# A change to a kernel

A Trainium2 kernel in raw Bass. Each change is traced through the code before it is run; then its result is given, and at the end why.

## The inputs

From the reference program:

~~~python
kernel_name = 'mk_gnn_preln_d1_gnn_r8_7d2c9c'
~~~

The reference program's inputs, by name, type and shape:

~~~text
x: float32 [6250, 128]
src: int32 [100000]
dst: int32 [100000]
edge_type_8: int32 [100000]
node_type_8: int32 [6250]
L0_gnn_Wk: float32 [2, 8, 128, 128]
L0_gnn_Wq: float32 [2, 8, 128, 128]
L0_gnn_Wv: float32 [2, 8, 128, 128]
L0_gnn_Wa: float32 [2, 8, 128, 128]
L0_gnn_pri: float32 [2, 8, 8]
L0_gnn_Watt: float32 [2, 8, 8, 16, 16]
L0_gnn_Wmsg: float32 [2, 8, 8, 16, 16]
L0_gnn_skip: float32 [2, 8]
L0_gnn_ln_g: float32 [2, 128]
L0_gnn_ln_b: float32 [2, 128]
L0_gnn_Wff: float32 [128, 128]
L0_gnn_bff: float32 [128]
~~~

## The kernel

This version passes the check below. Parts that the changes do not touch are left out, as marked.

~~~python
import concourse.bass as bass
from concourse import mybir
from contextlib import ExitStack
F32 = mybir.dt.float32
BF16 = mybir.dt.bfloat16
I32 = mybir.dt.int32
ALU = mybir.AluOpType
ACT = mybir.ActivationFunctionType
AX = mybir.AxisListType
P = 128
N = 6250
E = 100000
D = 128
H = 8
HS = D // H
TN = 8
R = 8
L = 2
# ... lines 19 to 22 left out
G = 14
GH = G * H
B = 56
# ... lines 26 to 32 left out
BIG = 1e30
# ... lines 34 to 44 left out
def constants(nc, sb, sem, weights):
# ... lines 46 to 54 left out
    c["row"] = sb("row_iota", [P, P])
    c["before"] = sb("before", [P, P])
    c["ones"] = sb("ones", [P, P])
    c["tile_mask"] = sb("tile_mask", [GH, G])
    c["head_of_row"] = sb("head_of_row", [GH, H])
    c["head_of_feature"] = sb("head_of_feature", [H, D])
# ... lines 61 to 63 left out
    with nc.sbuf_tensor("iota_i", [P, P], I32) as iota_i, nc.Block() as block:
        @block.gpsimd
        def _(pool):
            g = nc.gpsimd
            g.memset(c["ones"][:, :], 1.0).then_inc(made, 1)
# ... lines 69 to 71 left out
            one = c["ones"]
            g.affine_select(out=c["ident"][:, :], in_=one[:, :], compare_op=ALU.is_equal, fill=0.0, base=0,
# ... lines 74 to 76 left out
            g.affine_select(out=c["head_of_feature"][:, :], in_=one[0:H, :], compare_op=ALU.is_ge, fill=0.0,
                            base=0, pattern=[[1, D]], channel_multiplier=-HS).then_inc(made, 1)
            g.affine_select(out=c["tile_mask"][:, :], in_=one[0:GH, 0:G], compare_op=ALU.is_ge, fill=0.0,
                            base=0, pattern=[[-H, G]], channel_multiplier=1).then_inc(made, 1)
# ... lines 81 to 83 left out
            g.affine_select(out=c["tile_mask"][:, :], in_=c["tile_mask"][:, :], compare_op=ALU.is_ge,
                            fill=0.0, base=H - 1, pattern=[[H, G]], channel_multiplier=-1).then_inc(made, 1)
        @block.vector
        def _(dve):
            dve.wait_ge(made, 9)
            nc.vector.tensor_copy(c["number"][:, :], c["number_i"][:, :]).then_inc(copied, 1)
            nc.vector.tensor_copy(c["row"][:, :], iota_i[:, :]).then_inc(copied, 1)
            nc.vector.tensor_copy(c["type_iota"][:, :], iota_i[:, 0:TN]).then_inc(copied, 1)
            nc.vector.tensor_reduce(c["head_of_row"][:, :],
                                    c["ident"][0:GH, 0:GH].rearrange("p (g h) -> p h g", h=H),
                                    axis=AX.X, op=ALU.add).then_inc(copied, 1)
    return c
def load_linears(engine, c, weights, l):
    if l < L:
        for n, name in enumerate(("Wk", "Wv", "Wq")):
# ... lines 99 to 101 left out
def edge_lists(nc, c, sem, x, ntype, dst, src, etype, edge_dst, edge_key, unsorted, tab, scratch, weights):
# ... lines 103 to 106 left out
    with ExitStack() as st:
        sb = lambda n, sh, d=F32: st.enter_context(nc.sbuf_tensor(n, sh, d))
        pb = lambda n, sh: st.enter_context(nc.psum_tensor(n, sh, F32))
# ... lines 110 to 115 left out
        ends_, size, tiles_, upto, shift_ = (sb(f"l_{n}", [P, TN]) for n in ("ends", "size", "tiles", "upto", "shift"))
# ... lines 117 to 126 left out
        with nc.Block() as block:
            @block.sync
            def _(sp):
# ... lines 130 to 146 left out
                sp.dma_start(scratch["q"][0:NP, :].rearrange("(p t) d -> p t d", t=NT), blank_q[:, :, :].to_broadcast([P, NT, D])).then_inc(s["stored"], 16)
                sp.wait_ge(s["stored"], 64)
            @block.vector
            def _(dve):
# ... lines 151 to 156 left out
                def per_kind(a):
                    return a[:, :].rearrange("p (k o) -> p k o", o=1).to_broadcast([P, TN, NT])
# ... lines 159 to 169 left out
                then(v.tensor_copy(tab["row_b"][:, :], c["row"][:, :]))
# ... lines 171 to 173 left out
                v.scalar_tensor_tensor(out=srcs[:, :], in0=srcs[:, :], scalar=float(R), in1=rels[:, :],
                                       op0=ALU.mult, op1=ALU.add).then_inc(s["keyed"], 1)
                dve.wait_ge(s["pe"], 1)
                then(v.tensor_copy(kind_of[:, :], ps_kind[:, 0:NT]))
                then(v.tensor_tensor(one_of[:, :, :], kind_of[:, :].rearrange("p (o t) -> p o t", o=1).to_broadcast([P, TN, NT]),
                                     per_kind(c["type_iota"]), ALU.is_equal))
# ... lines 180 to 190 left out
                then(v.tensor_tensor_scan(upto[:, :], tiles_[:, :], tiles_[:, :], 0.0, ALU.add, ALU.max))
                then(v.tensor_tensor(shift_[:, :], upto[:, :], tiles_[:, :], ALU.subtract))
                then(v.scalar_tensor_tensor(out=shift_[:, :], in0=shift_[:, :], scalar=float(P), in1=ends_[:, :], op0=ALU.mult, op1=ALU.subtract))
# ... lines 194 to 197 left out
                then(v.tensor_tensor(order["at"][:, :, :], order["at"][:, :, :], one_of[:, :, :], ALU.mult))
                then(v.reduce_sum(place[:, :], order["at"][:, :, :].rearrange("p k t -> p t k"), axis=AX.X))
                then(v.tensor_scalar(astray[:, :], kind_of[:, :], float(TN), AWAY, ALU.is_equal, ALU.mult))
# ... lines 201 to 206 left out
                then(v.tensor_tensor(tab["at_place"][:, :, :], tab["row_b"][:, :].rearrange("p (o e) -> p o e", o=1).to_broadcast([P, NT, P]),
                                     place_lo[:, :].rearrange("p (t o) -> p t o", o=1).to_broadcast([P, NT, P]), ALU.is_equal))
                then(v.tensor_tensor(tab["in_tile"][:, :, :], tab["row_b"][:, 0:TT].rearrange("p (o e) -> p o e", o=1).to_broadcast([P, NT, TT]),
                                     place_hi[:, :].rearrange("p (t o) -> p t o", o=1).to_broadcast([P, NT, TT]), ALU.is_equal))
                then(v.tensor_scalar(hi_of[:, :], c["row"][:, 0:NT], float(NOWHERE), None, ALU.subtract))
                then(v.tensor_scalar(lo_of[:, :], hi_of[:, :], 0.0, c["number"][:, 0:1], ALU.mult, ALU.add))
                for n, a in enumerate((hi_of, lo_of)):
                    then(v.tensor_tensor(numbers[:, :, n, :], tab["in_tile"][:, :, :],
                                         a[:, :].rearrange("p (t o) -> p t o", o=1).to_broadcast([P, NT, TT]), ALU.mult))
# ... lines 216 to 219 left out
                then(v.tensor_copy(tile_n[:, :], c["row"][:, 0:TT]))
                then(v.tensor_tensor(reached[:, :, :], tile_n[:, :].rearrange("p (t o) -> p t o", o=1).to_broadcast([P, TT, TN]),
                                     upto[:, :].rearrange("p (o k) -> p o k", o=1).to_broadcast([P, TT, TN]), ALU.is_ge))
# ... lines 223 to 225 left out
                then(v.tensor_tensor(tab["type"][:, :, :], kind[:, :].rearrange("p (t o) -> p t o", o=1).to_broadcast([P, TT, TN]),
                                     c["type_iota"][:, :].rearrange("p (o k) -> p o k", o=1).to_broadcast([P, TT, TN]), ALU.is_equal))
                dve.wait_ge(s["pe"], 3)
                then(v.tensor_scalar(id_f[:, :], ps_id[:, 0:TT], float(P), float(P * NOWHERE), ALU.mult, ALU.add))
# ... lines 230 to 234 left out
            def _(pe):
# ... lines 236 to 241 left out
                t.matmul(ps_all[:, 0:TN * NT], c["ones"][:, :], kinds, start=True, stop=True).then_inc(s["pe"], 1)
# ... lines 243 to 251 left out
            def _(act):
                act.wait_ge(s["filled"], 7 + 2 * L)
                with nc.allow_non_contiguous_dma(reason="small weights, once"):
                    for l in range(L):
                        for i, name in enumerate(("Watt", "Wmsg")):
                            for hd in range(H):
# ... lines 258 to 260 left out
                        for hd in range(H):
                            nc.scalar.dma_start(c["pri"][l][hd * HS:(hd + 1) * HS, :],
                                                weights["pri"][l, hd:hd + 1, :].to_broadcast([HS, R])).then_inc(c["relations_in"], 16)
                        nc.scalar.dma_start(c["skip"][l][:, :], weights["skip"][l:l + 1, :].to_broadcast([P, TN])).then_inc(c["relations_in"], 16)
# ... lines 265 to 270 left out
def edge_sort(nc, c, sem, edge_dst, edge_key, unsorted, slots):
    s = Signals(sem, "sort")
    C1, C2 = 10, 6
    with ExitStack() as st:
        sb = lambda n, sh, d=F32: st.enter_context(nc.sbuf_tensor(f"s_{n}", sh, d))
        dst, key = sb("dst", [P, T], I32), sb("key", [P, T], I32)
        dstf, number = sb("dstf", [P, T]), sb("number", [P, T])
        after, diag, same = sb("after", [P, P]), sb("diag", [P, P]), sb("same", [P, P])
        zero, count, run = sb("zero", [P, NT]), sb("count", [P, NT]), sb("run", [P, NT])
        col, rank, total, held, place = (sb(n, [P, 1]) for n in ("col", "rank", "total", "held", "place"))
# ... lines 281 to 289 left out
        with nc.Block() as block:
# ... lines 291 to 303 left out
            def _(dve):
                v = nc.vector
                def chain(at):
# ... lines 307 to 313 left out
                with where_unsorted(dve):
                    then = chain(0)
                    then(v.memset(zero[:, :], 0.0))
                    then(v.tensor_tensor(after[:, :], c["ones"][:, :], c["before"][:, :], ALU.subtract))
# ... lines 318 to 320 left out
                    with dve.Fori(0, T) as t:
                        dve.wait_ge(s["go"], t * 3 + 1)
                        then = chain(t * C1 + 4)
                        then(v.tensor_copy(col[:, :], dstf[:, bass.ds(t, 1)]))
                        then(v.tensor_copy(idx[:, :], dst[:, bass.ds(t, 1)]))
                        then(v.tensor_scalar(diag[:, :], c["ident"][:, :], col[:, 0:1], None, ALU.mult))
                        dve.wait_ge(s["pe"], t + 1)
                        then(v.tensor_scalar(same[:, :], ps[:, :], col[:, 0:1], None, ALU.is_equal))
                        then(v.reduce_sum(total[:, :], same[:, :], axis=AX.X))
                        then(v.tensor_tensor(same[:, :], same[:, :], after[:, :], ALU.mult))
                        then(v.reduce_sum(rank[:, :], same[:, :], axis=AX.X))
# ... lines 332 to 334 left out
                        then(v.tensor_tensor(total[:, :], total[:, :], held[:, :], ALU.add), wait=False)
                    then = chain(4 + T * C1)
# ... lines 337 to 341 left out
                    with dve.Fori(0, T) as t:
                        dve.wait_ge(s["go"], (t + T) * 3 + 2)
                        then = chain(t * C2 + (4 + T * C1 + 3))
# ... lines 345 to 353 left out
            def _(pe):
                with where_unsorted(pe):
                    with pe.Fori(0, T) as t:
                        pe.wait_ge(s["dv"], t * C1 + 7)
                        nc.tensor.matmul(ps[:, :], c["ones"][:, :], diag[:, :], start=True, stop=True).then_inc(s["pe"], 1)
                    pe.wait_ge(s["dv"], 4 + T * C1 + 1)
                    nc.tensor.matmul(ps1[:, :], c["before"][:, :], run[:, NT - 1:NT], start=True, stop=True).then_inc(s["pe"], 1)
            @block.gpsimd
            def _(pool):
# ... lines 363 to 366 left out
                with where_unsorted(pool):
                    pool.wait_ge(s["slots"], 16)
                    ready()
                    with pool.Fori(0, T) as t:
# ... lines 371 to 375 left out
                        g.indirect_dma_start(out=slots[:, :], out_offset=at(idx), in_=total[:, :], in_offset=None).then_inc(s["put"], 16)
# ... lines 377 to 394 left out
def edge_tables(nc, c, sem, x, edge_dst, edge_key, tab, scratch):
    s = Signals(sem, "tables")
    with ExitStack() as st:
        sb = lambda n, sh, d=F32: st.enter_context(nc.sbuf_tensor(n, sh, d))
# ... lines 399 to 413 left out
        has, pre, tot, run, num, cf = (sb(f"e_{n}", [P, NT]) for n in ("has", "pre", "tot", "run", "num", "cf"))
# ... lines 415 to 427 left out
        with nc.Block() as block:
            @block.sync
            def _(sp):
# ... lines 431 to 447 left out
                for to, of in ((tab["new"], scratch["new"]), (tab["pass"], scratch["pas"])):
                    sp.dma_start(to[:, :], of.rearrange("(p w) -> p w", p=1).to_broadcast([H, T])).then_inc(s["rows_in"], 16)
                rank_d = scratch["rank16"][0:EP].rearrange("(b g o e) -> g o b e", g=G, e=P, o=1)
                for g in range(G):
                    sp.dma_start(tab["ranks"][g * H:(g + 1) * H, :, :], rank_d[g].to_broadcast([H, B, P])).then_inc(s["lrb_in"], 16)
# ... lines 453 to 460 left out
            def _(dve):
# ... lines 462 to 483 left out
                then(v.tensor_tensor(r3, c3, c3[:, :, 0:1].to_broadcast([Q, K7, P]), ALU.subtract))
                then(v.tensor_scalar(new_f[:, :], s3[:, :, 0], -BIG, None, ALU.mult))
                v.tensor_copy(rank_b[:, :], rank[:, :]).then_inc(s["rank16"], 1)
                did(v.scalar_tensor_tensor(out=pas_f[:, :], in0=r3[:, :, P - 1], scalar=-BIG, in1=new_f[:, :],
                                           op0=ALU.mult, op1=ALU.add))
                did(v.tensor_scalar(trash[:, :], c["row"][:, 0:TT], float(P), float(NP), ALU.mult, ALU.add))
                then(v.tensor_copy(row_of[:, :, :], c["row"][:, :].rearrange("p (r o) -> p r o", o=1).to_broadcast([P, P, G])))
# ... lines 491 to 496 left out
                def hots(b, u, i):
                    if i is not None:
                        dve.wait_ge(s["counted"], b - HOTS + 1)
                    v.tensor_tensor(hot_lo[u][:, :, :], row_of[:, :, :],
                                    lo_t[:, bass.ds(b * G, G)].rearrange("p (o g) -> p o g", o=1).to_broadcast([P, P, G]),
                                    ALU.is_equal).then_inc(s["hot"], 1)
                    v.tensor_tensor(hot_hi[u][:, :, :], row_of[:, 0:NT, :],
                                    hi_t[:, bass.ds(b * G, G)].rearrange("p (o g) -> p o g", o=1).to_broadcast([P, NT, G]),
                                    ALU.is_equal).then_inc(s["hot"], 1)
# ... lines 506 to 511 left out
                then(v.tensor_scalar(has[:, :], ps_h[:, :], 1.0, None, ALU.min))
# ... lines 513 to 523 left out
                then(v.tensor_tensor(pre[:, :], pre[:, :], has[:, :], ALU.mult))
# ... lines 525 to 530 left out
                for k, a in enumerate((slot_hi, slot_lo)):
                    v.tensor_tensor(slots[:, :, k, :], tab["in_tile"][:, :, :],
                                    a[:, :].rearrange("p (t o) -> p t o", o=1).to_broadcast([P, NT, TT]), ALU.mult).then_inc(s["slots"], 1)
                dve.wait_ge(s["pe"], 6)
                then(v.tensor_scalar(slot_f[:, :], ps_slot[:, 0:TT], float(P), float(P * NOWHERE), ALU.mult, ALU.add))
                then(v.tensor_tensor(slot_f[:, :], slot_f[:, :], ps_slot[:, TT:2 * TT], ALU.add))
                did(v.tensor_tensor(tab["slot"][:, :], slot_f[:, :], trash[:, :], ALU.min))
                then(v.tensor_scalar(away_f[:, :], ps_slot[:, 0:TT], 0.0, AWAY, ALU.is_ge, ALU.mult))
                then(v.scalar_tensor_tensor(out=sum_f[:, :], in0=ps_slot[:, TT:2 * TT], scalar=float(NT), in1=away_f[:, :], op0=ALU.mult, op1=ALU.add))
# ... lines 540 to 543 left out
            def _(act):
                act.wait_ge(s["pe"], 3)
                nc.scalar.activation(tiles_of(lo_t[:, :]), ps_t[1][:, 0:K7, 0:Q], ACT.Copy).then_inc(s["lows"], 1)
                act.wait_ge(s["rank_ps"], 1)
                nc.scalar.activation(tiles_of(tab["rank"][:, :]), ps_t[1][:, 0:K7, 0:Q], ACT.Copy).then_inc(s["rank_t"], 1)
            @block.tensor
            def _(pe):
# ... lines 551 to 553 left out
                for i, a in enumerate((keyf, lo, hi)):
# ... lines 555 to 564 left out
                def count(b, u):
                    pe.wait_ge(s["hot"], b * 2 + 2)
# ... lines 567 to 574 left out
                t.matmul(ps_s[:, 64:64 + NT], c["before"][:, :], has[:, :], start=True, stop=True)
                t.matmul(ps_s[:, 128:128 + NT], c["ones"][:, :], has[:, :], start=True, stop=True).then_inc(s["pe"], 1)
# ... lines 577 to 596 left out
def node_stage(nc, c, s, own, spent, l, tab, scratch, acc, weights, out):
    first, last = l == 0, l == L
# ... lines 599 to 605 left out
        before = l if signals is not ag_in else l - 1
        return 16 * (before * len(range(at % turns, TT, turns)) + times)
    with ExitStack() as st:
        sb = lambda n, sh, d=F32: st.enter_context(nc.sbuf_tensor(f"n{l}_{n}", sh, d))
        pb = lambda n, sh: st.enter_context(nc.psum_tensor(f"n{l}_{n}", sh, F32))
# ... lines 611 to 616 left out
        if first:
            off = sb("off", [P, TT])
        xr = tab["x"] if first else sb("xr", [P, TT, D]) if last else None
        if not first:
# ... lines 621 to 646 left out
        with nc.Block(no_gpsimd_drain=True) as block:
            @block.sync
            def _(sp):
# ... lines 650 to 652 left out
                if not first:
# ... lines 654 to 658 left out
                if last:
                    load(gain_in[:, :], weights["ln_g"][l - 2:l - 1, :].to_broadcast([P, D]), s["w_small"])
                    load(shift_in[:, :], weights["ln_b"][l - 2:l - 1, :].to_broadcast([P, D]), s["w_small"])
                    load(bff[:, :], weights["bff"].rearrange("(o d) -> o d", o=1).to_broadcast([P, D]), s["w_small"])
# ... lines 663 to 665 left out
            def _(dve):
                v = nc.vector
                regs = [[dve.alloc_register(f"dve_kind{l}_{u}{k}") for k in range(4)] for u in range(3)]
                if not first:
# ... lines 670 to 674 left out
                    v.tensor_tensor(by_type[:, :, :], tab["type"][:, :, :],
                                    gates[:, :].rearrange("p (o t) -> p o t", o=1).to_broadcast([P, TT, TN]), ALU.mult).then_inc(s["by_type"], 1)
# ... lines 677 to 681 left out
                if not last:
                    dve.wait_ge(c["relations_in"], 16 * 3 * (H + 1) * L)
                    v.tensor_scalar(pri[:, :], pri[:, :], float(HS) ** -0.5, None, ALU.mult).then_inc(s["pri"], 1)
                    dve.wait_ge(s["pri"], 1)
                    v.tensor_tensor(bd[0][:, :, :], bd[0][:, :, :],
                                    pri[:, :].rearrange("p (r o) -> p r o", o=1).to_broadcast([P, R, 2 * HS]),
                                    ALU.mult).then_inc(s["built"], 1)
                def kind(i, ahead):
                    four = regs[i // 4 % 3]
                    if ahead and i % 4 == 0:
                        dve.reg_load(four, tab["tile_type"][0:1, i:i + 4])
                    return dve.snap(four[i % 4], min_val=0, max_val=TN - 1)
                def weights_of(i):
                    k = kind(i, first)
# ... lines 696 to 707 left out
                def residual(i):
                    v.tensor_tensor(h[:, i, :], h[:, i, :], gain_in[:, :], ALU.mult).then_inc(s["h_gain"], 1)
# ... lines 710 to 717 left out
                def mix(i):
                    u = i % 2
                    dve.wait_ge(s["differ"], i + 1)
                    v.scalar_tensor_tensor(out=h[:, i, :], in0=act_out[u][:, :], scalar=al[:, i:i + 1], in1=h[:, i, :],
                                           op0=ALU.mult, op1=ALU.add).then_inc(s["mix"], 1)
                def statistics(i):
                    u = i % 2
                    if not first:
# ... lines 726 to 728 left out
                    v.bn_stats(stats[u][:, :], xr[:, i, 0:D] if first else h[:, i, :]).then_inc(s["stats"], 1)
# ... lines 730 to 732 left out
                def variances(k):
                    four = slice(4 * k, 4 * k + 4)
                    dve.wait_ge(s["mean_var"], 4 * k + 4)
                    v.tensor_scalar(var[:, four], mean_var[:, four, 1], EPS, None, ALU.add).then_inc(s["var"], 1)
                def inverses(k):
                    four = slice(4 * k, 4 * k + 4)
                    dve.wait_ge(s["root"], k + 1)
                    v.reciprocal(rstd[:, four], var[:, four]).then_inc(s["rstd"], 1)
                    if first:
                        dve.wait_ge(s["rstd"], k + 1)
                        v.scalar_tensor_tensor(out=off[:, four], in0=mean_var[:, four, 0], scalar=-1.0, in1=rstd[:, four],
                                               op0=ALU.mult, op1=ALU.mult).then_inc(s["off"], 1)
                def normalise(i):
                    dve.wait_ge(s["rstd"], i // 4 + 1)
                    v.tensor_scalar(h[:, i, :], h[:, i, :], mean_var[:, i, 0:1], rstd[:, i:i + 1],
                                    ALU.subtract, ALU.mult).then_inc(s["norm"], 1)
                def flags(k):
                    part = slice(k * B // 4, (k + 1) * B // 4)
                    of, ranks = tab["seam"][:, part, :], tab["ranks"][:, part, :]
# ... lines 752 to 754 left out
                    v.tensor_scalar(of[:, :, 1:P], of[:, :, 1:P], -BIG, None, ALU.mult).then_inc(s["flag_ends"], 1)
# ... lines 756 to 774 left out
                def step(i):
                    if last and real(i):
                        result(i)
                    if real(i + 10) and not first:
# ... lines 779 to 783 left out
                    if real(i + 8) and not first:
# ... lines 785 to 790 left out
                    if first and i in FLAG_STEPS:
                        flags(FLAG_STEPS.index(i))
                    if real(i + 8) and not first:
# ... lines 794 to 796 left out
                    if real(i + 3) and not first:
# ... lines 798 to 806 left out
            def _(act):
                a = nc.scalar
                if not first:
                    for k in range(1, GROUPS, 2):
                        n = min(ABOUT, NT - k * ABOUT)
                        act.wait_ge(s["sums_t"], k + 1)
                        a.activation(agg[:, k * ABOUT:k * ABOUT + n, :].rearrange("p g d -> p (g d)"), wide[:, k % 4, 0:n * D], ACT.Copy).then_inc(s["agg_a"], 1)
                    a.activation(gates[:, :], skip[:, :], ACT.Sigmoid).then_inc(s["gates"], 1)
                def sums_turned(i):
# ... lines 816 to 818 left out
                    a.activation(ag_t[i % 2][:, :], ps_ag[:, 0:P], ACT.Copy).then_inc(s["ag_t"], 1)
# ... lines 820 to 824 left out
                def root(k):
                    four = slice(4 * k, 4 * k + 4)
                    act.wait_ge(s["var"], k + 1)
                    a.activation(var[:, four], var[:, four], ACT.Sqrt).then_inc(s["root"], 1)
                def normed(i):
                    act.wait_ge(s["off"], i // 4 + 1)
                    a.activation(h[:, i, :], xr[:, i, 0:D], ACT.Relu, bias=off[:, i:i + 1], scale=rstd[:, i:i + 1]).then_inc(s["norm"], 1)
                def rows_turned(i):
# ... lines 833 to 835 left out
                    if first:
                        ins = a.activation(ht[i % 2][:, :], ps_turn[:, 0:P], ACT.Copy)
                    else:
                        ins = a.activation(ht[i % 2][:, :], ps_turn[:, 0:P], ACT.Identity, bias=shift[:, 0:1], scale=gain[:, 0:1])
                    ins.then_inc(s["ht"], 1)
                def rows_out(i, q):
# ... lines 842 to 845 left out
                    a.activation(kv[i % KV][:, :, :, q * 32:(q + 1) * 32].rearrange("p r a f -> p a r f"),
                                 wide[:, q, :].rearrange("p (a r f) -> p a r f", a=2, r=R), ACT.Copy).then_inc(s["kv_a"], 1)
                def projected(i):
# ... lines 849 to 851 left out
                    a.activation(kv_t[i % 2][:, :, :], pairs(ps_out), ACT.Copy).then_inc(s["kv_t"], 1)
                def queries_out(i):
# ... lines 854 to 856 left out
                    a.activation(q_sb[i % NQ][:, :], ps_out[:, 2 * P:3 * P], ACT.Copy).then_inc(s["q_sb"], 1)
                def step(i):
# ... lines 859 to 868 left out
                    if real(i + 3) and first:
                        normed(i + 3)
                    if real(i + 9) and not first:
                        silu(i + 9)
                    if real(i + 10) and not first:
# ... lines 874 to 876 left out
            def _(pe):
                t = nc.tensor
                if not first:
# ... lines 880 to 912 left out
                def relate(i):
                    pe.wait_ge(s["kv_t"], i + 1)
                    if i == 0:
                        pe.wait_ge(s["built"], 1)
                        if not first:
# ... lines 918 to 933 left out
                def step(i):
# ... lines 935 to 938 left out
                    if real(i + 9) and not first:
# ... lines 940 to 942 left out
                    if real(i + 10) and not first:
# ... lines 944 to 948 left out
            def _(pool):
# ... lines 950 to 962 left out
                    pool.wait_ge(s["kv_v"], 2 * i + 2)
                    g.indirect_dma_start(out=scratch["kv"].rearrange("(n r) d -> n (r d)", r=R), out_offset=at(tab["id"], i),
                                         in_=kv[i % KV][:, :, :, :].rearrange("p r a d -> p (r a d)"), in_offset=None,
                                         bounds_check=N - 1, oob_is_err=False).then_inc(kv_put[i % KV], 16)
                def put_out(i):
                    pool.wait_ge(s["y"], i + 1)
                    g.indirect_dma_start(out=out[:, :], out_offset=at(tab["id"], i), in_=y[i % NQ][:, :], in_offset=None,
                                         bounds_check=N - 1, oob_is_err=False).then_inc(q_put[i % NQ], 16)
                if not first:
                    for i in range(AG - 1):
                        gather(i)
                def step(i):
                    if real(i + 9 + AG) and not first:
                        gather(i + 9 + AG)
                    if real(i):
                        if last:
                            put_out(i)
                        else:
                            put_kv(i)
                    if real(i + 1) and not last:
                        put_q(i + 1)
                over(step)
                for u in range(NQ):
                    pool.wait_ge(q_put[u], count(q_put, u, len(range(u, TT, NQ))))
                if not last:
                    for u in range(KV):
                        pool.wait_ge(kv_put[u], count(kv_put, u, len(range(u, TT, KV))))
FOUR = 4
BANKS = 3
EDGE_TILES = -(-E // P)
SIZES = (G,) * (B - 1) + (EDGE_TILES - (B - 1) * G,)
BATCHES = len(SIZES)
FIRST = tuple(sum(SIZES[:b]) for b in range(BATCHES + 1))
FOURS = tuple(tuple(range(g, min(g + FOUR, n)) for g in range(0, n, FOUR)) for n in SIZES)
GROUP = tuple(sum(len(fours) for fours in FOURS[:b]) for b in range(BATCHES + 1))
UNTIL = tuple(FIRST[b] + four[-1] + 1 for b in range(BATCHES) for four in FOURS[b])
def edge_stage(nc, c, s, rows_in, spent, l, tab, scratch, acc, weights):
    q_in = [s[f"q_in{u}"] for u in range(2)]
    ranks_in = [s[f"ranks_in{u}"] for u in range(2)]
    EARLY = 8
    with ExitStack() as st:
        sb = lambda n, sh, d=F32: st.enter_context(nc.sbuf_tensor(f"g{l}_{n}", sh, d))
        pb = lambda n, sh: st.enter_context(nc.psum_tensor(f"g{l}_{n}", sh, F32))
        rows = [sb(f"rows{j}", [P, G, 2 * D]) for j in range(U)]
        qw = [sb(f"qw{u}", [P, G, D]) for u in range(2)]
        rank_row = sb("rank_row", [P, G * P], BF16)
        hot_t = [sb(f"hot_t{u}", [P, G, P]) for u in range(2)]
        hot = [sb(f"hot{u}", [P, G, P]) for u in range(2)]
        score = sb("score", [P, G, H])
        top, shifted, exp_t, total, alpha = (sb(n, [GH, P]) for n in ("top", "shifted", "exp_t", "total", "alpha"))
        ends = sb("ends", [GH, 4, G])
        tops, sums_of = sb("tops", [H, T + 1]), sb("sums_of", [H, T + 1])
# ... lines 1015 to 1021 stand in the diff
        ps_q = [pb(f"ps_q{u}", [P, FOUR, D]) for u in range(BANKS)]
        ps_sum = [pb(f"ps_sum{u}", [P, FOUR, P]) for u in range(BANKS)]
        ps_a, ps_b = pb("ps_a", [P, 512]), pb("ps_b", [P, 512])
# ... lines 1025 to 1031 stand in the diff
                body(b)
        def in_flight(b):
            return tuple(b - n if 0 <= b - n < BATCHES else None for n in range(3))
        def loaded(b, late):
            return 16 * sum(max(n - EARLY, 0) if late else min(n, EARLY) for n in SIZES[b % U:b + 1:U])
        def windows(engine, regs, b, g):
            if g == 0:
                at, n = FIRST[b] // G * NB, SIZES[b]
                engine.reg_load(regs[0:n], tab["w0"][0:1, at:at + n])
            return engine.snap(regs[g], min_val=0, max_val=N)
        with nc.Block(no_gpsimd_drain=True) as block:
            @block.sync
            def _(sp):
                spent.clear(sp)
                regs = [sp.alloc_register(f"sp_window{l}_{k}") for k in range(G)]
                def ranks(b):
                    of = scratch["rank16"][FIRST[b] * P:FIRST[b + 1] * P].rearrange("(o w) -> o w", o=1)
                    sp.dma_start(rank_row[:, 0:SIZES[b] * P], of.to_broadcast([P, SIZES[b] * P])).then_inc(ranks_in[b % 2], 16)
                def batch(b):
                    if b >= 2:
                        sp.wait_ge(s["spread"], GROUP[b - 1])
                    for g in range(SIZES[b]):
                        w = windows(sp, regs, b, g)
                        sp.dma_start(qw[b % 2][:, g, :], scratch["q"][bass.ds(w, P), :]).then_inc(q_in[b % 2], 16)
                    if b + 1 < BATCHES:
                        sp.wait_ge(s["hot_t"], b + 1)
                        ranks(b + 1)
                ranks(0)
                load_linears(sp, c, weights, l + 1)
                over(batch, 0)
                sp.wait_ge(c["w_in"], 16 * (3 + 4 * min(l + 1, L - 1) + (l + 1) // L))
            @block.gpsimd
            def _(pool):
                g_ = nc.gpsimd
                def batch(b):
                    for g in range(SIZES[b]):
                        if g % FOUR == 0 and b >= U:
                            pool.wait_ge(s["sums"], GROUP[b - U] + g // FOUR + 1)
                        at = FIRST[b] + g
                        g_.indirect_dma_start(out=rows[b % U][:, g, :], out_offset=None, in_=scratch["kv"][:, :],
                                              in_offset=bass.IndirectOffsetOnAxis(ap=tab["key"][:, at:at + 1], axis=0)).then_inc(rows_in[2 * (b % U) + (g >= EARLY)], 16)
                over(batch, 0)
            @block.vector
            def _(dve):
                v = nc.vector
                def one_hot(b):
                    n = SIZES[b]
                    dve.wait_ge(ranks_in[b % 2], 16 * (b // 2 + 1))
                    if b >= 2:
                        dve.wait_ge(s["spread"], GROUP[b - 1])
                    v.tensor_tensor(hot_t[b % 2][:, 0:n, :].rearrange("p g e -> p (g e)"), rank_row[:, 0:n * P], number_ps.to_broadcast([P, n * P]),
                                    ALU.is_equal).then_inc(s["hot_t"], 1)
                def one_hot_by_edge(b):
                    at, n = FIRST[b], SIZES[b]
# ... lines 1086 to 1092 stand in the diff
                        dve.wait_ge(rows_in[2 * (b % U)], loaded(b, False))
                    if k * FOUR == EARLY:
                        dve.wait_ge(rows_in[2 * (b % U) + 1], loaded(b, True))
                    half = rows[b % U][:, four[0]:four[-1] + 1, 0:D]
                    dve.wait_ge(s["spread"], GROUP[b] + k + 1)
                    v.tensor_tensor(half, half, ps_q[(GROUP[b] + k) % BANKS][:, 0:len(four), :], ALU.mult).then_inc(s["prod"], 1)
                def scores(b):
                    n = SIZES[b]
                    dve.wait_ge(s["prod"], GROUP[b + 1])
                    v.reduce_sum(score[:, 0:n, :], rows[b % U][:, 0:n, 0:D].rearrange("p g (h d) -> p g h d", h=H),
                                 axis=AX.X).then_inc(s["score"], 1)
                def of_tiles(a, rows_):
                    return c["tile_mask"][0:rows_, :].rearrange("p (o g) -> p o g", o=1).to_broadcast([rows_, 2, G]), \
                        a[0:rows_, 0:P:P - 1].rearrange("p (a o) -> p a o", o=1).to_broadcast([rows_, 2, G])
# ... lines 1107 to 1116 stand in the diff
                    v.tensor_tensor(ends[0:m, 0:2, :], mask, two, ALU.mult).then_inc(s["ends"], 1)
# ... lines 1118 to 1126 stand in the diff
                    v.reciprocal(inverse[0:m, :], total[0:m, :]).then_inc(s["chain"], 1)
                    dve.wait_ge(s["chain"], b * CHAIN + 5)
                    v.tensor_tensor(alpha[0:m, :], exp_t[0:m, :], inverse[0:m, :], ALU.mult).then_inc(s["alpha"], 1)
                def joined_tops(b):
                    at, n = FIRST[b], SIZES[b]
                    dve.wait_ge(s["ends_ps"], b + 1)
                    v.tensor_tensor_scan(tops[:, at + 1:at + 1 + n], tab["pass"][:, at:at + n], last_top[:, 0:n],
                                         tops[:, at:at + 1], ALU.add, ALU.max).then_inc(s["chain"], 1)
                    dve.wait_ge(s["chain"], b * CHAIN + 6)
                    v.tensor_tensor(before[:, 0:n], tops[:, at:at + n], tab["new"][:, at:at + n], ALU.add).then_inc(s["chain"], 1)
                    dve.wait_ge(s["chain"], b * CHAIN + 7)
                    v.tensor_tensor(joint[:, 0:n], before[:, 0:n], first_top[:, 0:n], ALU.max).then_inc(s["chain"], 1)
                    dve.wait_ge(s["chain"], b * CHAIN + 8)
                    v.tensor_tensor(below[:, 1, 0:n], first_top[:, 0:n], joint[:, 0:n], ALU.subtract).then_inc(s["below"], 1)
                    v.tensor_tensor(below[:, 0, 0:n], before[:, 0:n], joint[:, 0:n], ALU.subtract).then_inc(s["below"], 1)
                def joined_sums(b):
                    at, n = FIRST[b], SIZES[b]
                    dve.wait_ge(s["grown"], b + 1)
                    v.scalar_tensor_tensor(out=coeff[:, 0:n], in0=tab["pass"][:, at:at + n], scalar=0.0, in1=grown[:, 0, 0:n], op0=ALU.is_equal, op1=ALU.mult).then_inc(s["chain"], 1)
                    v.scalar_tensor_tensor(out=add[:, 0:n], in0=tab["pass"][:, at:at + n], scalar=0.0, in1=grown[:, 1, 0:n], op0=ALU.is_lt, op1=ALU.max).then_inc(s["chain"], 1)
                    v.tensor_tensor(part[:, 1, 0:n], grown[:, 1, 0:n], first_sum[:, 0:n], ALU.mult).then_inc(s["chain"], 1)
                    dve.wait_ge(s["chain"], b * CHAIN + 10)
                    v.tensor_tensor(add[:, 0:n], add[:, 0:n], last_sum[:, 0:n], ALU.mult).then_inc(s["chain"], 1)
                    dve.wait_ge(s["chain"], b * CHAIN + 12)
                    v.tensor_tensor_scan(sums_of[:, at + 1:at + 1 + n], coeff[:, 0:n], add[:, 0:n], sums_of[:, at:at + 1],
                                         ALU.mult, ALU.add).then_inc(s["chain"], 1)
                    dve.wait_ge(s["chain"], b * CHAIN + 13)
                    v.tensor_tensor(part[:, 0, 0:n], grown[:, 0, 0:n], sums_of[:, at:at + n], ALU.mult).then_inc(s["chain"], 1)
                    dve.wait_ge(s["chain"], b * CHAIN + 14)
                    v.tensor_tensor(whole[:, 0:n], part[:, 0, 0:n], part[:, 1, 0:n], ALU.add).then_inc(s["chain"], 1)
                    dve.wait_ge(s["chain"], b * CHAIN + 15)
                    v.reciprocal(whole[:, 0:n], whole[:, 0:n]).then_inc(s["chain"], 1)
# ... lines 1159 to 1172 stand in the diff
                    half = rows[b % U][:, 0:n, D:2 * D].rearrange("p g (h d) -> p g h d", h=H)
                    v.tensor_tensor(half, half, alpha_ps[:, 0:n * H].rearrange("p (g h o) -> p g h o", h=H, o=1).to_broadcast([P, n, H, HS]),
                                    ALU.mult).then_inc(s["message"], 1)
                def step(b):
                    new, mid, old = in_flight(b)
                    has = lambda batch, k: batch is not None and k < len(FOURS[batch])
                    if has(new, 0):
                        products(new, 0)
# ... lines 1181 to 1196 stand in the diff
                        joined_sums(mid)
                    if has(new, 2):
# ... lines 1199 to 1215 stand in the diff
            def _(act):
                a = nc.scalar
# ... lines 1218 to 1229 stand in the diff
                        if tile > 0:
                            act.wait_ge(s["joined"], tile)
# ... lines 1232 to 1243 stand in the diff
                    if mid is not None:
                        act.wait_ge(s["shifted"], mid + 1)
                        a.activation(exp_t[0:SIZES[mid] * H, :], shifted[0:SIZES[mid] * H, :], ACT.Exp).then_inc(s["exp_t"], 1)
                    if has(old, 0):
                        means(old, 0)
                    if has(old, 1):
                        means(old, 1)
                    if mid is not None:
                        act.wait_ge(s["below"], 2 * mid + 2)
                        a.activation(grown[:, :, 0:SIZES[mid]], below[:, :, 0:SIZES[mid]], ACT.Exp).then_inc(s["grown"], 1)
                    if has(old, 2):
                        means(old, 2)
                    if mid is not None:
                        act.wait_ge(s["scale_ps"], mid + 1)
                        a.activation(scale[mid % 2][:, :, 0:SIZES[mid]], scale_ps[:, 0:2 * SIZES[mid]].rearrange("p (a g) -> p a g", a=2), ACT.Copy).then_inc(s["scale_sb"], 1)
                    if has(old, 3):
                        means(old, 3)
                    if new is not None:
                        flags(new)
                over(step, 2)
                act.wait_ge(s["joined"], EDGE_TILES)
            @block.tensor
            def _(pe):
                t = nc.tensor
                def sums(b, k):
                    q = GROUP[b] + k
                    if k == 0:
                        pe.wait_ge(s["message"], b + 1)
                        pe.wait_ge(s["hot"], b + 1)
                    if q >= BANKS:
                        pe.wait_ge(s["joined"], UNTIL[q - BANKS])
                    for n, g in enumerate(FOURS[b][k]):
                        ins = t.matmul(ps_sum[q % BANKS][:, n, :], rows[b % U][:, g, D:2 * D], hot[b % 2][:, g, :], start=True, stop=True)
                    ins.then_inc(s["sums"], 1)
                def spread(b, k):
                    q = GROUP[b] + k
                    if k == 0:
                        pe.wait_ge(q_in[b % 2], 16 * sum(SIZES[b % 2:b + 1:2]))
                        pe.wait_ge(s["hot_t"], b + 1)
                    if q >= BANKS:
                        pe.wait_ge(s["prod"], q - BANKS + 1)
                    for n, g in enumerate(FOURS[b][k]):
                        ins = t.matmul(ps_q[q % BANKS][:, n, :], hot_t[b % 2][:, g, :], qw[b % 2][:, g, :], start=True, stop=True)
                    ins.then_inc(s["spread"], 1)
                def step(b):
                    new, mid, old = in_flight(b)
                    has = lambda batch, k: batch is not None and k < len(FOURS[batch])
                    if has(new, 0):
                        spread(new, 0)
                    if mid is not None:
                        m = SIZES[mid] * H
                        pe.wait_ge(s["score"], mid + 1)
                        t.transpose(score_t[0:m, :], score[:, 0:SIZES[mid], :].rearrange("p g h -> p (g h)"), c["ident"][:, :]).then_inc(s["score_t"], 1)
                    if has(new, 1):
                        spread(new, 1)
                    if has(old, 0):
                        sums(old, 0)
                    if has(new, 2):
                        spread(new, 2)
                    if has(old, 1):
                        sums(old, 1)
                    if mid is not None:
# ... lines 1306 to 1308 left out
                        t.transpose(alpha_ps[:, 0:m], alpha[0:m, :], c["ident"][0:m, 0:m]).then_inc(s["alpha_ps"], 1)
                    if has(new, 3):
                        spread(new, 3)
                    if has(old, 2):
                        sums(old, 2)
                    if has(old, 3):
                        sums(old, 3)
                    if mid is not None:
                        pe.wait_ge(s["share"], mid + 1)
                        t.matmul(scale_ps[:, 0:2 * SIZES[mid]], c["head_of_feature"][:, :], share[:, :, 0:SIZES[mid]], start=True, stop=True).then_inc(s["scale_ps"], 1)
                over(step, 2)
CHAIN = 16
def gnn(nc: bass.Bass, x, src, dst, edge_type_8, node_type_8, Wk, Wq, Wv, Wa, pri, Watt, Wmsg, skip, ln_g, ln_b,
# ... lines 1322 to 1329 left out
    with ExitStack() as st:
        sb = lambda n, s, d=F32: st.enter_context(nc.sbuf_tensor(n, s, d))
        sem = lambda n: st.enter_context(nc.semaphore(n))
        c = constants(nc, sb, sem, weights)
        tab = dict(key=sb("edge_key_sb", [P, T + U * G], I32), tile_type=sb("tile_type", [1, TT], I32),
                   seam=sb("seam_flags", [GH, B, P + 1], BF16),
                   w0=sb("window_starts_sb", [1, B * NB], I32), new=sb("tile_new_sb", [H, T], BF16),
                   id=sb("node_id", [P, TT], I32), slot=sb("node_slot", [P, TT], I32), sum_row=sb("node_sum_row", [P, TT], I32), type=sb("node_type", [P, TT, TN], BF16))
        tab["pass"] = sb("tile_pass_sb", [H, T], BF16)
# ... lines 1339 to 1343 left out
        tab["ranks"] = early.enter_context(nc.sbuf_tensor("tile_ranks", [GH, B, P], BF16))
# ... lines 1345 to 1379 left out
~~~

## The check

Each version is built for the chip and then run in the instruction-level simulator with its race detector on. The run must end, and the outputs must be finite and agree with the reference within bounds. A version can fail by a data race, a semaphore race, a deadlock, NaN or inf, wrong values, a read of memory that it has not written, or a refusal by the build. The simulator fills memory that was never written with NaN and refuses most reads of bytes that still belong to an earlier tile.

## Change 1, to the kernel above

~~~diff
--- before.py
+++ after.py
@@ -1015,7 +1015,6 @@
         before, joint, coeff, add = (sb(n, [H, G]) for n in ("before", "joint", "coeff", "add"))
         below, grown, part, share = (sb(n, [H, 2, G]) for n in ("below", "grown", "part", "share"))
         whole = sb("whole", [H, G])
-        seam = sb("seam", [GH, P + 1], BF16)
         same = sb("same", [GH, P + 1], BF16)
         scale = [sb(f"scale{u}", [P, 2, G]) for u in range(2)]
         gained = [sb(f"gained{u}", [P, FOUR]) for u in range(BANKS)]
@@ -1025,7 +1024,7 @@
         score_t, ends_ps = ps_a[0:GH, 0:P], ps_a[0:H, P:P + 4 * G]
         fwd, upto, number_ps = ps_a[0:GH, 2 * P:3 * P], ps_a[0:GH, 3 * P:4 * P], ps_a[:, 2 * P - 1:2 * P]
         inverse = fwd
-        alpha_ps, scale_ps = ps_b[:, 0:GH], ps_b[:, P:P + 2 * G]
+        alpha_ps, scale_ps, row_ps = ps_b[:, 0:GH], ps_b[:, P:P + 2 * G], ps_b[:, 2 * P:3 * P]
         first_top, last_top, first_sum, last_sum = (ends_ps[:, n * G:(n + 1) * G] for n in range(4))
         def over(body, more):
             for b in range(BATCHES + more):
@@ -1086,7 +1085,7 @@
                     if b >= 2:
                         dve.wait_ge(s["sums"], GROUP[b - 1])
                     v.tensor_tensor(hot[b % 2][:, 0:n, :], tab["rank"][:, at:at + n].rearrange("p (g o) -> p g o", o=1).to_broadcast([P, n, P]),
-                                    c["row"][:, :].rearrange("p (o r) -> p o r", o=1).to_broadcast([P, n, P]), ALU.is_equal).then_inc(s["hot"], 1)
+                                    row_ps.rearrange("p (o r) -> p o r", o=1).to_broadcast([P, n, P]), ALU.is_equal).then_inc(s["hot"], 1)
                 def products(b, k):
                     four = FOURS[b][k]
                     if k == 0:
@@ -1107,10 +1106,9 @@
                 def own_maxima(b):
                     m = SIZES[b] * H
                     dve.wait_ge(s["score_t"], b + 1)
-                    dve.wait_ge(s["flags"], 2 * b + 2)
-                    v.tensor_tensor_scan(fwd[0:m, :], seam[0:m, 0:P], score_t[0:m, :], -BIG, ALU.add, ALU.max).then_inc(s["chain"], 1)
+                    v.tensor_tensor_scan(fwd[0:m, :], tab["seam"][0:m, b, 0:P], score_t[0:m, :], -BIG, ALU.add, ALU.max).then_inc(s["chain"], 1)
                     dve.wait_ge(s["chain"], b * CHAIN + 1)
-                    v.tensor_tensor_scan(top[0:m, ::-1], seam[0:m, 1:P + 1][:, ::-1], fwd[0:m, ::-1], -BIG, ALU.add, ALU.max).then_inc(s["chain"], 1)
+                    v.tensor_tensor_scan(top[0:m, ::-1], tab["seam"][0:m, b, 1:P + 1][:, ::-1], fwd[0:m, ::-1], -BIG, ALU.add, ALU.max).then_inc(s["chain"], 1)
                     dve.wait_ge(s["chain"], b * CHAIN + 2)
                     v.tensor_tensor(shifted[0:m, :], score_t[0:m, :], top[0:m, :], ALU.subtract).then_inc(s["shifted"], 1)
                     mask, two = of_tiles(top, m)
@@ -1118,9 +1116,10 @@
                 def own_shares(b):
                     m = SIZES[b] * H
                     dve.wait_ge(s["exp_t"], b + 1)
+                    dve.wait_ge(s["flags"], b + 1)
                     v.tensor_tensor_scan(upto[0:m, :], same[0:m, 0:P], exp_t[0:m, :], 0.0, ALU.mult, ALU.add).then_inc(s["chain"], 1)
                     dve.wait_ge(s["chain"], b * CHAIN + 3)
-                    v.tensor_tensor_scan(total[0:m, ::-1], seam[0:m, 1:P + 1][:, ::-1], upto[0:m, ::-1], -BIG, ALU.add, ALU.max).then_inc(s["chain"], 1)
+                    v.tensor_tensor_scan(total[0:m, ::-1], tab["seam"][0:m, b, 1:P + 1][:, ::-1], upto[0:m, ::-1], -BIG, ALU.add, ALU.max).then_inc(s["chain"], 1)
                     dve.wait_ge(s["chain"], b * CHAIN + 4)
                     mask, two = of_tiles(total, m)
                     v.tensor_tensor(ends[0:m, 2:4, :], mask, two, ALU.mult).then_inc(s["ends"], 1)
@@ -1159,14 +1158,6 @@
                     dve.wait_ge(s["chain"], b * CHAIN + 16)
                     v.tensor_tensor(share[:, :, 0:n], part[:, :, 0:n], whole[:, 0:n].rearrange("p (o g) -> p o g", o=1).to_broadcast([H, 2, n]),
                                     ALU.mult).then_inc(s["share"], 1)
-                def gains(b, k):
-                    four, q = FOURS[b][k], GROUP[b] + k
-                    dve.wait_ge(s["scale_sb"], b + 1)
-                    dve.wait_ge(s["sums"], q + 1)
-                    if q >= BANKS:
-                        dve.wait_ge(s["joined"], UNTIL[q - BANKS])
-                    v.tensor_tensor(gained[q % BANKS][:, 0:len(four)], ps_sum[q % BANKS][:, 0:len(four), 0], scale[b % 2][:, 1, four[0]:four[-1] + 1],
-                                    ALU.mult).then_inc(s["gained"], 1)
                 def messages(b):
                     n = SIZES[b]
                     dve.wait_ge(s["alpha_ps"], b + 1)
@@ -1181,16 +1172,12 @@
                     if mid is not None:
                         one_hot_by_edge(mid)
                         own_maxima(mid)
-                    if has(old, 0):
-                        gains(old, 0)
                     if has(new, 1):
                         products(new, 1)
                     if b + 1 < BATCHES:
                         one_hot(b + 1)
                     if mid is not None:
                         own_shares(mid)
-                    if has(old, 1):
-                        gains(old, 1)
                     if mid is not None:
                         joined_tops(mid)
                         messages(mid)
@@ -1199,17 +1186,14 @@
                         products(new, 2)
                     if has(new, 3):
                         products(new, 3)
-                    if has(old, 2):
-                        gains(old, 2)
                     if new is not None:
                         scores(new)
-                    if has(old, 3):
-                        gains(old, 3)
                 v.memset(acc[:, :], 0.0).then_inc(s["zeroed"], 1)
                 v.memset(tops[:, 0:1], -BIG).then_inc(s["zeroed"], 1)
                 v.memset(sums_of[:, 0:1], 0.0).then_inc(s["zeroed"], 1)
                 v.tensor_copy(number_ps, c["number"][:, :]).then_inc(s["zeroed"], 1)
-                dve.wait_ge(s["zeroed"], 4)
+                v.tensor_copy(row_ps, c["row"][:, :]).then_inc(s["zeroed"], 1)
+                dve.wait_ge(s["zeroed"], 5)
                 one_hot(0)
                 over(step, 2)
             @block.scalar
@@ -1218,12 +1202,19 @@
                 regs = [act.alloc_register(f"act_window{l}_{k}") for k in range(G)]
                 def means(b, k):
                     q = GROUP[b] + k
+                    act.wait_ge(s["sums"], q + 1)
+                    if k == 0:
+                        act.wait_ge(s["scale_sb"], b + 1)
+                    if q >= BANKS:
+                        act.wait_ge(s["joined"], UNTIL[q - BANKS])
+                    for n, g in enumerate(FOURS[b][k]):
+                        a.activation(gained[q % BANKS][:, n:n + 1], ps_sum[q % BANKS][:, n, 0:1], ACT.Copy,
+                                     scale=scale[b % 2][:, 1, g:g + 1]).then_inc(s["gained"], 1)
                     for n, g in enumerate(FOURS[b][k]):
                         w, tile = windows(act, regs, b, g), FIRST[b] + g
-                        if n == 0:
-                            act.wait_ge(s["gained"], q + 1)
+                        act.wait_ge(s["gained"], tile + 1)
                         if tile == 0:
-                            act.wait_ge(s["zeroed"], 4)
+                            act.wait_ge(s["zeroed"], 5)
                         else:
                             act.wait_ge(s["copied"], tile)
                         a.activation(acc[:, bass.ds(w + 1, P - 1)], ps_sum[q % BANKS][:, n, 1:P], ACT.Copy).then_inc(s["copied"], 1)
@@ -1232,12 +1223,10 @@
                         at = acc[:, bass.ds(w, 1)]
                         a.activation(at, at, ACT.Identity, scale=scale[b % 2][:, 0, g:g + 1], bias=gained[q % BANKS][:, n:n + 1]).then_inc(s["joined"], 1)
                 def flags(b):
-                    m, first = SIZES[b] * H, FIRST[b] % G * H
+                    m = SIZES[b] * H
                     if b >= 1:
                         act.wait_ge(s["alpha"], b)
-                    of_batch = tab["seam"][first:first + m, FIRST[b] // G, :]
-                    a.activation(seam[0:m, :], of_batch, ACT.Copy).then_inc(s["flags"], 1)
-                    a.activation(same[0:m, :], of_batch, ACT.Relu, bias=c["ones"][first:first + m, 0:1]).then_inc(s["flags"], 1)
+                    a.activation(same[0:m, :], tab["seam"][0:m, b, :], ACT.Relu, bias=c["ones"][0:m, 0:1]).then_inc(s["flags"], 1)
                 def step(b):
                     new, mid, old = in_flight(b)
                     has = lambda batch, k: batch is not None and k < len(FOURS[batch])
~~~

### Trace

1. The hunks, in order.
- a: the SBUF tile `seam` is dropped.
- b: new name `row_ps = ps_b[:, 2 * P:3 * P]`, in the bank of `alpha_ps` and `scale_ps`.
- c: `one_hot_by_edge` reads `row_ps` for `c["row"]`.
- d: `own_maxima` reads `tab["seam"][0:m, b, ...]` and loses its `flags` wait.
- e: `own_shares` gains `wait_ge(s["flags"], b + 1)` and reads `tab["seam"]`.
- f, g, h: `gains` and its four calls leave VectorE.
- i: VectorE fills `row_ps`; `zeroed` goes from 4 to 5.
- j: ScalarE `means` writes `gained` column by column from `ps_sum`; `gained` counts tiles; new waits on `sums`, `scale_sb`, `joined`.
- k: `flags` writes only `same`, one increment per batch.

2. Numbers. EDGE_TILES = ceil(100000/128) = 782. SIZES is 55 × 14 and then 782 − 770 = 12. A full batch has four groups (4, 4, 4, 2), so GROUP[b] = 4b; batch 55 has three groups, and GROUP[56] = 223. FIRST[b] = 14b, so `FIRST[b] % G * H` = 0 and `FIRST[b] // G` = b. The new index `tab["seam"][0:m, b, :]` names the bytes the old copy read.

3. `tab["seam"]` on VectorE. It is allocated in `gnn`, outlives the stage, and is written by `flags(k)` in the first node stage. Both SBUF and BF16 are unchanged for the scan operand. All slices start at partition 0, and each scan has one PSUM input (`score_t`, `fwd` or `upto`). The reversed slice `1:P + 1` lies within P + 1 columns. The order against the node stage rests on the block boundary; the writer is VectorE in an earlier block.

4. `flags` count. `flags(b)` brings the semaphore to b + 1, and `own_shares(b)` waits for b + 1 before reading `same`: 1 for b = 0, 56 for b = 55. The overwrite of `same` by `flags(b)` waits for `alpha` ≥ b, which `own_shares(b − 1)` posts after its chained scans. Both directions are closed.

5. `zeroed`. Five instructions post 1 each, and both waits ask for 5, the full count. `row_ps` is written in fp32, a 4-byte dtype, before `one_hot(0)` and before any `one_hot_by_edge`. In `one_hot_by_edge` it is the only PSUM input, since `tab["rank"]` is written as the SBUF output of an activation copy. The matmul into `scale_ps` with `start=True` does not damage it: the Trainium skill, "PSUM — Partial Sum Buffer", states that the first-matmul flag clears bits and leaves data alone.

6. Bank sharing. `ps_b` is [128, 512] fp32, 2048 bytes per partition, one bank. `alpha_ps` is columns 0 to 111, `scale_ps` 128 to 155, `row_ps` 256 to 383, all on 128 partitions. The same page states that two engines on one bank and quadrant at once collide even at disjoint columns, read against read included. The question is whether each read of `row_ps` is ordered against every TensorE and ScalarE access to `ps_b`.

7. The accesses to `ps_b` per batch j, all in step j + 1 of their engine:
- TensorE transposes into `alpha_ps`.
- VectorE `messages(j)` reads it after `alpha_ps` ≥ j + 1.
- TensorE writes `scale_ps` after `share` ≥ j + 1, as its last instruction of the step.
- ScalarE copies `scale_ps` after `scale_ps` ≥ j + 1.
- New: VectorE `one_hot_by_edge(j)` reads `row_ps` near the start of step j + 1.

The candidates for overlap with `one_hot_by_edge(mid)` are the `scale_ps` write and the `scale_ps` read of batch mid − 1.

8. Against the TensorE write. In VectorE step b, `products(b, 0)` comes first and waits for `spread` ≥ GROUP[b] + 1. `spread(b, 0)` is in TensorE step b, after the `scale_ps` matmul for batch b − 2 at the end of step b − 1. The Trainium skill, "TensorE: Matmul & The Clock Gate", states that matmuls end in program order, so that write is done for b ≤ 55. In step 56, `new` is None and `products` is skipped. `one_hot_by_edge(55)` then waits only for `sums` ≥ GROUP[54] = 216, posted by `sums(53, 3)` in TensorE step 55, which precedes the `scale_ps` matmul for batch 54. That matmul is released by `share` ≥ 55, posted in VectorE step 55 by `joined_sums(54)`. Afterwards VectorE runs `products(55, 2)` (needs `spread` ≥ 223, issued earlier than that matmul), `scores(55)` and then the read of `row_ps`. No printed wait orders the matmul against it.

9. Against the ScalarE read, first trips. VectorE step 2 runs `one_hot_by_edge(1)`; b < 2, so it has no wait. ScalarE step 1 reads `scale_ps` for batch 0 once `scale_ps` ≥ 1. What VectorE has learned from ScalarE by then is `exp_t` ≥ 1, `flags` ≥ 1 and `grown` ≥ 1. The `grown` activation for batch 0 precedes the scale copy in ScalarE step 1, and `flags` = 1 was posted in step 0. Through TensorE, the `joined` waits in `sums` begin at q = 3, in step 2, later than `spread(2, 0)`. So nothing tells VectorE that the copy has finished. Both are released at nearly the same moment: the `scale_ps` matmul frees ScalarE, and the next matmuls, `spread(2, 0)`, free `products(2, 0)`, directly followed by the 14 × 128 element read of `row_ps`.

10. Middle trip, step 20. `one_hot_by_edge(19)` waits for `sums` ≥ GROUP[18] = 72, from `sums(17, 3)`, q = 71, which waited for `joined` ≥ UNTIL[68], group 0 of batch 17. That is `means(17, 0)` in ScalarE step 19, ahead of the copy of `scale_ps` for batch 18 in the same step. ScalarE now has more work in `means(17, 0..2)` before that copy, so the copy can fall late, into the read of `row_ps`. The only VectorE wait on `scale_sb` was in `gains`, stood after `one_hot_by_edge` in the step, and is removed. The pair on bank `ps_b` is unordered in every step from 2 to 56.

11. Other waits lost with `gains`. The next `alpha_ps` transpose, for batch mid, must follow the ScalarE copy of batch mid − 1. In step b, `sums(old, 0)` with q = 4·old waits for `joined` ≥ UNTIL[q − 3], group 1 of batch old − 1, which precedes that copy. `alpha` for mid follows `exp_t` ≥ mid + 1, posted in ScalarE step b after the copy in step b − 1; the waits before the transpose (lines 1306 to 1308) are left out. This path appears ordered through `exp_t`.

12. `means`. `gained` reaches tile + 1 after that tile's column is written: tiles 0 to 3 give 1 to 4, and tile 781 gives 782. Only ScalarE posts it. For the reuse of `gained[q % 3]` and `ps_sum[q % 3]`, ScalarE waits for `joined` ≥ UNTIL[q − 3], and TensorE waits the same before overwriting. `scale_sb` ≥ b + 1 was posted one step earlier on the same engine, so it cannot block for ever. `sums` ≥ q + 1 needs only earlier `joined` counts. `ps_sum` now has ScalarE as its only reader. Whether a Copy activation takes a pointer `scale` is not stated; the Trainium skill does not say.

13. Weighing. Counts, indices and first writes hold, and no wait cycle was found. The fault is the new VectorE read of `row_ps` in bank `ps_b`, unordered against the ScalarE read of `scale_ps` from step 2 on, and against the TensorE write in step 56. The bytes are disjoint, so detection depends on the bank rule and possibly on timing. A refusal of the Copy with pointer scale would come earlier but has no support. The forecast is a PSUM bank conflict.

Verdict before the run: it fails with a data race (chance of passing: 30 in 100).

### Result

The version failed with a data race.

~~~text
PsumBankConflict: PSUM bank conflict (core 0): DVE READ(g0_ps_b) and the earlier Activation READ(g0_ps_b) both use PSUM bank 7, partitions 0-31, and nothing orders them: the earlier instruction is Activation instruction #413 and engine DVE is only synchronized with Activation instructions through #412.
Prior Instruction I-16663 : ACT Activation wait:S[edges_scale_ps]>=1 out=[dt.float32@g0_scale0_set:[[28, 128], [1, 28]]] in=[dt.float32@g0_ps_b_set+128:[[512, 128], [1, 28]], 0, 1, 0] func=ActivationFunctionType.Copy  update:S[edges_scale_sb]++1
Current Instruction I-13324 : DVE TensorTensor out=[dt.float32@g0_hot1_set:[[1792, 128], [1, 1792]]] in=[dt.bfloat16@edge_rank_sb_set+14:[[784, 128], [1, 14], [0, 128]], dt.float32@g0_ps_b_set+256:[[512, 128], [0, 14], [1, 128]]] op=AluOpType.is_equal  update:S[edges_hot]++1
~~~

## Trying a fix

Step 9 found it: Activation's read of `g0_ps_b` at +128, I-16663, is batch 0's `scale_ps` copy, `scale_sb` = 1; DVE's read at +256, I-13324, is `one_hot_by_edge(1)`. Waiting there for `scale_sb` ≥ b also covers step 8's TensorE write.

~~~diff
--- before.py
+++ after.py
@@ -1085,4 +1085,6 @@
                     if b >= 2:
                         dve.wait_ge(s["sums"], GROUP[b - 1])
+                    if b >= 1:
+                        dve.wait_ge(s["scale_sb"], b)
                     v.tensor_tensor(hot[b % 2][:, 0:n, :], tab["rank"][:, at:at + n].rearrange("p (g o) -> p g o", o=1).to_broadcast([P, n, P]),
                                     row_ps.rearrange("p (o r) -> p o r", o=1).to_broadcast([P, n, P]), ALU.is_equal).then_inc(s["hot"], 1)
~~~

`scale_sb` reaches b only after the copy of batch b − 1, itself behind the `scale_ps` matmul, so both precede the `row_ps` read. Later `ps_b` users follow `share`, or likely `alpha`, posted after that read. The awaited copy belongs to ScalarE step b and needs nothing from VectorE step b + 1, so no cycle appears. The risk is a fault hidden later, in `means` or its Copy with pointer scale. Chance of passing: 86 in 100.

The patched version passed the check.

The run confirms that `scale_sb` ≥ b orders each `row_ps` read behind the previous batch's copy, and that no cycle or later fault shows in the simulator; the patched version was not run on a chip. The patch cures the fault and keeps the whole change. It gives up the overlap of `one_hot_by_edge(b)` with the `scale_ps` copy of batch b − 1. The `alpha` clause in the forecast rests on left-out lines, as its "likely" says.

## Why change 1 failed

The deciding rule is in the Trainium skill, "PSUM — Partial Sum Buffer": two engines on one bank and quadrant at once collide, even as reads at disjoint columns. Before the change the operand was `c["row"]` in SBUF, so `one_hot_by_edge` touched no PSUM bank and needed no order against ScalarE's copy of `scale_ps`.

By that page a chip is harmed where the reads overlap: status 1004 and mostly wrong read data (not run on a chip).

The trace in hindsight. Step 9 decided it, naming the reported pair; step 6 gave the rule. Step 8's second fault, the `scale_ps` matmul for batch 54 against `one_hot_by_edge(55)`, is absent from the patched version: `scale_sb` ≥ 55 follows `scale_ps` ≥ 55.

Step 10 holds, its "only" included: the VectorE code of `edge_stage` is printed whole across the kernel and the diff, `messages` with it, and no wait on `scale_sb` stands there outside `gains`. Steps 3 and 11 rested on left-out lines. Step 12's last sentence is wrong: the page "ScalarE: Activation LUTs" states of an ACTIVATE in general that its scale and bias may be immediates or per-partition pointers. The passing run bears this out for Copy: the build and the simulator accept it with a pointer `scale`. Step 12's "needs only earlier `joined` counts" also passes over the waits of `sums(b, 0)` on `message` and `hot`, which VectorE posts one step earlier, so its conclusion stands. The failing run also shows that detection went by missing order, whatever the timing.

To carry over. When a change moves an operand into free columns of a PSUM bank already in use, list every other engine's access to that bank and quadrant, reads included, and find the wait, or the chain of waits, that orders each against the new access. Check the first and last loop trips separately, where conditional waits are skipped.
